# A change to a kernel

A Trainium2 kernel in Tile. Each change is traced through the code before it is run; then its result is given, and at the end why.

## The inputs

From the reference program:

~~~python
kernel_name = 'mk_seq_postln_d1_jaxref_r4_43dfb8'
~~~

The reference program's inputs, by name, type and shape:

~~~text
L0_attn_x: float32 [8, 1024, 256]
L0_attn_Wq: float32 [256, 1024]
L0_attn_bq: float32 [1024]
L0_attn_Wk: float32 [256, 1024]
L0_attn_bk: float32 [1024]
L0_attn_Wv: float32 [256, 1024]
L0_attn_bv: float32 [1024]
L0_attn_Wo: float32 [1024, 256]
L0_attn_bo: float32 [256]
L0_ffn_in_proj_w: float32 [768, 256]
L0_ffn_in_proj_b: float32 [768]
L0_ffn_out_proj_w: float32 [256, 256]
L0_ffn_out_proj_b: float32 [256]
L0_ffn_ln1_g: float32 [256]
L0_ffn_ln1_b: float32 [256]
L0_ffn_ln2_g: float32 [256]
L0_ffn_ln2_b: float32 [256]
L0_ffn_wg: float32 [256, 8]
L0_ffn_w1: float32 [8, 256, 1024]
L0_ffn_b1: float32 [8, 1024]
L0_ffn_w2: float32 [8, 1024, 256]
L0_ffn_b2: float32 [8, 256]
~~~

## The kernel

This version passes the check below. Parts that the changes do not touch are left out, as marked.

~~~python
from contextlib import ExitStack
import concourse.bass as bass
import concourse.tile as tile
from concourse import mybir
from concourse.masks import make_identity, make_upper_triangular
from concourse._compat import with_exitstack
FP = mybir.dt.float32
BF = mybir.dt.bfloat16
AF = mybir.ActivationFunctionType
ALU = mybir.AluOpType
AX = mybir.AxisListType
PSUM = bass.MemoryType.PSUM
P = 128
D = 256
DC = D // P
H1, C1 = 16, 64
HID = H1 * C1
L, N = 8, 1024
NT = L * N // P
NJ = N // P
E, FF = 8, 1024
FC = FF // P
CAP = L * N // E
EPS = 1e-5
MASKED = 1e30
@with_exitstack
def fused_kernel(ctx: ExitStack, tc: tile.TileContext, a: dict, out: bass.AP):
    nc = tc.nc
    const = ctx.enter_context(tc.tile_pool(name="const", bufs=1))
    small = ctx.enter_context(tc.tile_pool(name="small", bufs=4))
    ident = const.tile([P, P], FP, name="ident")
    make_identity(nc, ident)
    mhalf = const.tile([P, 1], FP, name="mhalf")
    nc.gpsimd.memset(mhalf, -0.5)
    dram = ctx.enter_context(tc.tile_pool(name="dram", bufs=1, space=bass.MemoryType.DRAM))
    x1_d = dram.tile([L * N, D], FP, name="x1_d")
    def norm_scalars(r):
        st = small.tile([P, 6], FP, name="st")
        nc.vector.bn_stats(out=st, in_=r)
        mv = small.tile([P, 2], FP, name="mv")
        nc.vector.bn_aggr(out=mv, in_=st)
        ve = small.tile([P, 1], FP, name="ve")
        nc.gpsimd.tensor_scalar(ve, mv[:, 1:2], EPS, None, ALU.add)
        rs = small.tile([P, 1], FP, name="rs")
        nc.gpsimd.tensor_tensor(rs, ve, mhalf, ALU.pow)
        return mv[:, 0:1], rs
    def normalise(o, r):
        mean, rs = norm_scalars(r)
        nc.vector.tensor_scalar(o, r, mean, rs, ALU.subtract, ALU.mult)
    phase_a(tc, a, ident, x1_d, norm_scalars)
    late = ctx.enter_context(tc.tile_pool(name="late", bufs=1))
    x1 = late.tile([P, NT, D], FP, name="x1")
    x1_v = x1_d.rearrange("(l j p) d -> p l j d", p=P, j=NJ)
    for j in range(NJ):
        nc.sync.dma_start(x1.rearrange("p (l j) d -> p l j d", j=NJ)[:, :, j, :], x1_v[:, :, j, :])
    y1 = late.tile([P, NT, D], FP, name="y1")
    w12 = late.tile([P, DC, E, D], FP, name="w12")
    b12 = late.tile([E, D], FP, name="b12")
    lg = late.tile([P, NT, E], FP, name="lg")
    phase_b(tc, a, ident, x1, y1, w12, b12, lg, normalise)
    phase_c(tc, a, ident, x1, y1, w12, b12, lg, normalise, out)
def phase_a(tc, a, ident, x1_d, norm_scalars):
    nc = tc.nc
    G = 4
    NR = 4
    with (
        tc.tile_pool(name="aw", bufs=1) as wp,
        tc.tile_pool(name="ax", bufs=2) as xp,
        tc.tile_pool(name="ae", bufs=8) as ep,
        tc.tile_pool(name="aone", bufs=1) as op,
        tc.tile_pool(name="apair", bufs=3, space=PSUM) as pq,
        tc.tile_pool(name="aps", bufs=1, space=PSUM) as pps,
        tc.manual_schedule(),
    ):
# ... lines 75 to 77 left out
        def load(t):
            xT = xp.tile([P, DC, P], FP, name="xT")
            nc.sync.dma_start(xT, xT_d[:, :, t * P : (t + 1) * P])
            xT_of[t] = xT
        load(0)
        w, bias = {}, {}
        for n in ("k", "v", "q"):
            w[n] = wp.tile([P, DC, HID], FP, name=f"w{n}")
            nc.sync.dma_start(w[n], a[f"W{n}"].rearrange("(c p) f -> p c f", p=P))
        for n in ("k", "q"):
            bias[n] = wp.tile([P, HID], FP, name=f"b{n}")
            nc.scalar.dma_start(bias[n], a[f"b{n}"].partition_broadcast(P))
        nc.vector.tensor_scalar(bias["q"], bias["q"], C1**-0.5, None, ALU.mult)
        bv = wp.tile([P, HID // P], FP, name="bv")
        nc.scalar.dma_start(bv, a["bv"].rearrange("(c p) -> p c", p=P), allow_slow_non_contiguous=True)
        wo = wp.tile([P, HID // P, D], FP, name="wo")
        nc.sync.dma_start(wo, a["Wo"].rearrange("(c p) d -> p c d", p=P))
        bo = wp.tile([P, D], FP, name="bo")
        nc.scalar.dma_start(bo, a["bo"].partition_broadcast(P))
        sel = wp.tile([P, 4, 32], BF, name="sel")
        late = wp.tile([P, 32], BF, name="late")
        scratch = ep.tile([P, 2, 512], FP, name="e")
# ... lines 100 to 108 left out
        HH = HID // 2
        lim = {}
        for n, big in (("hi", 3e38), ("lo", -3e38)):
            lim[n] = wp.tile([P, HH], FP, name=f"lim_{n}")
# ... lines 113 to 116 left out
        for i in range(2):
            R = wp.tile([P, 4, 8, C1], FP, name=f"R{i}")
            nc.vector.memset(R, 0.0)
            Rs.append(R)
            Lt = wp.tile([P, 16, 4, 32], FP, name=f"L{i}")
# ... lines 122 to 129 left out
            V = wp.tile([P, 2, H1, 4, 32], FP, name=f"V{i}")
# ... lines 131 to 134 left out
        nd = wp.tile([P, 2, HID], FP, name="nd")
        state = {}
        def proj_k(t, half):
            if half == 0:
                state["k", t] = xp.tile([P, HID], FP, name="k")
            k = state["k", t]
            cols = slice(half * 512, half * 512 + 512)
            ps = pps.tile([P, 512], FP, name="ps")
            for c in range(DC):
                nc.tensor.matmul(ps, xT_of[t][:, c, :], w["k"][:, c, cols], start=c == 0, stop=c == DC - 1)
            nc.vector.tensor_tensor(k[:, cols], ps, bias["k"][:, cols], ALU.add)
        def proj_v(t, half):
            if half == 0:
                state["vT", t] = op.tile([P, HID // P, P], FP, name="vT")
            vT = state["vT", t]
            ps = pps.tile([P, 512], FP, name="ps")
# ... lines 151 to 166 left out
        def spread_v(t, ww, part):
            src = state["vT", t].rearrange("p i (w u a b) -> p i w u a b", w=2, u=4, a=4)
            V = Vs[ww].rearrange("p j (i r) u (a b) -> p j i r u a b", r=2, a=4)
            for qd in (2 * part, 2 * part + 1):
                for aa in range(4):
                    nc.vector.tensor_copy(
                        V[32 * aa : 32 * aa + 32, qd % 2, :, qd // 2, :, aa, 0:4],
                        src[32 * qd : 32 * qd + 32, :, ww, :, aa, :],
                    )
        def proj_q(t, half):
            if half == 0:
                state["qm", t] = xp.tile([P, 2, HID], FP, name="qm")
            qm = state["qm", t]
            cols = slice(half * 512, half * 512 + 512)
            ps = pps.tile([P, 512], FP, name="ps")
            for c in range(DC):
                nc.tensor.matmul(ps, xT_of[t][:, c, :], w["q"][:, c, cols], start=c == 0, stop=c == DC - 1)
            nc.vector.scalar_tensor_tensor(
                qm[:, 0, cols], ps, C1**-0.5, bias["q"][:, cols], ALU.mult, ALU.add
            )
        def extrema(t, half):
            k = state["k", t]
            cols = slice(half * HH, half * HH + HH)
            hi = op.tile([P, HH], FP, name="hi")
            nc.vector.tensor_tensor_scan(hi, lim["hi"], k[:, cols], 0.0, ALU.min, ALU.max)
            lo = op.tile([P, HH], FP, name="lo")
            nc.vector.tensor_tensor_scan(lo, lim["lo"], k[:, cols], 0.0, ALU.max, ALU.min)
            state["hilo", t, half] = hi, lo
        def maxima(t, half):
            qm = state["qm", t]
            hi, lo = state["hilo", t, half]
            cols = slice(half * HH, half * HH + HH)
            nc.vector.tensor_tensor(hi, hi, qm[:, 0, cols], ALU.mult)
            nc.vector.tensor_tensor(lo, lo, qm[:, 0, cols], ALU.mult)
            nc.vector.tensor_tensor(qm[:, 1, cols], hi, lo, ALU.max)
        def build(t, r):
# ... lines 203 to 205 left out
            R = Rs[r % 2].rearrange("(x b s) c h i -> x b s c (h i)", b=4, s=2)
# ... lines 207 to 217 left out
        def scores(t, c, which):
            r = c // 2
            R, Lt = Rs[r % 2], Ls[r % 2]
            h0 = (c % 2) * G
            pair = [pq.tile([P, 2, 512], FP, name="pair") for _ in range(2)]
            bank = [pair[u // 2][:, u % 2, :] for u in range(4)]
            heads = range(2 * which, 2 * which + 2) if which < 2 else range(4)
            n = 64 if which < 2 else 32
            nb = 512 // n
            for u in range(4):
                pr = slice(32 * u, 32 * u + 32)
                nc.tensor.matmul(
                    bank[u].rearrange("p (n i) -> p n i", i=n)[:, :, 0:32],
                    sel[pr].rearrange("p a j -> p (a j)"),
                    late[pr, None, :].to_broadcast([32, nb, 32]),
                    start=True,
                    stop=False,
                    skip_group_check=True,
                )
            jb = 0 if which < 2 else 1
            for x, h in enumerate(heads):
                for u in range(4):
                    pr = slice(32 * u, 32 * u + 32)
                    nc.tensor.matmul(
                        bank[u][:, x * 4 * n : (x + 1) * 4 * n].rearrange("p (b i) -> p b i", i=n),
                        Lt[pr, 2 * (h0 + h) + jb].rearrange("p a j -> p (a j)"),
                        R[pr, :, h0 + h, 64 - n :],
                        start=False,
                        stop=x == len(heads) - 1,
                        skip_group_check=True,
                    )
            es = []
            for i in range(2):
                e = ep.tile([P, 2, 512], FP, name="e")
                nc.scalar.activation(e, pair[i], AF.Exp)
                es.append(e)
            state["e", t, c, which] = es
        def sums(t, c, which):
            ww = c // 4
            h0 = (c % 4) * G
            ps = pps.tile([P, 512], FP, name="sum")
# ... lines 259 to 280 left out
            if which == 0:
                state["S", t, c] = xp.tile([P, 4, G, C1], FP, name="S")
            S = state["S", t, c]
# ... lines 284 to 295 left out
        def divide(t, part):
            if part == 0:
                state["att", t] = op.tile([P, HID], FP, name="att")
            att = state["att", t]
            cols = slice(part * 256, part * 256 + 256)
            nc.vector.reciprocal(att[:, cols], nd[:, 1, cols])
            nc.vector.tensor_tensor(att[:, cols], att[:, cols], nd[:, 0, cols], ALU.mult)
        def store(t):
            nc.sync.dma_start(x1_d[t * P : (t + 1) * P, :], state["x1o", t])
        def turn(t, half):
            if half == 0:
                state["attT", t] = op.tile([P, HID // P, P], FP, name="attT")
            att, attT = state["att", t], state["attT", t]
            ps = pps.tile([P, 512], FP, name="ps")
            for i in range(4):
                c = 4 * half + i
                nc.tensor.transpose(ps[:, i * P : (i + 1) * P], att[:, c * P : (c + 1) * P], ident)
            nc.scalar.copy(attT[:, 4 * half : 4 * half + 4, :], ps)
        def residual(t):
            xr = xp.tile([P, D], FP, name="xr")
            nc.sync.dma_start(xr, x_d[:, t, :])
            state["xr", t] = xr
        def residual_bias(t):
            xr = state["xr", t]
            nc.vector.tensor_tensor(xr, xr, bo, ALU.add)
        def output(t, half):
            attT = state["attT", t]
            if half == 0:
                state["po", t] = pps.tile([P, 512], FP, name="ps")
            ps = state["po", t]
            for c in range(4 * half, 4 * half + 4):
                nc.tensor.matmul(
                    ps[:, :D], attT[:, c, :], wo[:, c, :], start=c == 0, stop=c == HID // P - 1
                )
            if half == 1:
                r = op.tile([P, D], FP, name="r")
                nc.vector.tensor_tensor(r, ps[:, :D], state["xr", t], ALU.add)
                state["r", t] = r, norm_scalars(r)
        def normal(t):
            r, (mean, rs) = state["r", t]
            o = xp.tile([P, D], FP, name="x1o")
            nc.vector.tensor_scalar(o, r, mean, rs, ALU.subtract, ALU.mult)
            state["x1o", t] = o
        between = {
            0: ("+", proj_k, 0), 1: ("+", proj_k, 1), 2: ("+", proj_q, 0), 3: ("+", proj_q, 1),
            4: ("+", proj_v, 0), 5: ("+", proj_v, 1), 6: ("-", output, 0), 7: ("-", output, 1),
        }
        after = {4: ("-", turn, 0), 5: ("-", turn, 1)}
        fill_a = {
            0: [("", spread_v, 1, 0)],
            2: [("--", normal)],
            1: [("-", divide, 2)],
            3: [("+", extrema, 0)],
            4: [("+", maxima, 0), ("-", residual)],
            5: [("+", maxima, 1), ("-", residual_bias)],
            6: [("+", spread_v, 0, 0)],
            7: [("", divide, 0)],
# ... lines 353 to 359 left out
        }
        def side(t, job):
            if job is None:
                return
            which, fn, *args = job
            tt = t + {"+": 1, "": 0, "-": -1, "--": -2}[which]
            if 0 <= tt < NT:
                fn(tt, *args)
# ... lines 368 to 371 left out
        for half in range(2):
# ... lines 373 to 379 left out
        before = None
        for t in range(NT + 1):
            live, more = t < NT, t + 1 < NT
            for c in range(8):
# ... lines 384 to 407 left out
                side(t, after.get(c))
        normal(NT - 1)
        store(NT - 1)
def phase_b(tc, a, ident, x1, y1, w12, b12, lg, normalise):
    nc = tc.nc
    HW = 64
    B = P // L
    with (
        tc.tile_pool(name="bw", bufs=1) as wp,
        tc.tile_pool(name="bbig", bufs=1) as bp,
        tc.tile_pool(name="bwork", bufs=2) as kp,
        tc.tile_pool(name="bexp", bufs=2) as ep,
        tc.tile_pool(name="bp2", bufs=2, space=PSUM) as p2,
        tc.tile_pool(name="bp1", bufs=2, space=PSUM) as p1,
    ):
        wi = wp.tile([P, DC, 3 * D], FP, name="wi")
        nc.sync.dma_start(wi, a["in_wT"].rearrange("(c p) f -> p c f", p=P))
        bqk = wp.tile([P, 4], FP, name="bqk")
        nc.sync.dma_start(bqk, a["in_b_qk"].rearrange("(c p) -> p c", p=P))
        nc.vector.tensor_scalar(bqk[:, 0:2], bqk[:, 0:2], HW**-0.5, None, ALU.mult)
        wout = wp.tile([P, DC, D], FP, name="wout")
        nc.sync.dma_start(wout, a["out_wT"].rearrange("(c p) f -> p c f", p=P))
        rows = {}
        for n in ("in_b_v", "out_b", "ln1_g", "ln1_b"):
            rows[n] = wp.tile([P, D], FP, name=f"row_{n}")
            nc.scalar.dma_start(rows[n], a[n].partition_broadcast(P))
        wg = wp.tile([P, DC, E], FP, name="wg")
        nc.sync.dma_start(wg, a["wg"].rearrange("(c p) e -> p c e", p=P))
        nc.sync.dma_start(b12, a["b2"])
        b1r = wp.tile([P, FC, E], FP, name="b1r")
        nc.sync.dma_start(b1r, a["b1T"].rearrange("(c p) e -> p c e", p=P))
        b1z = wp.tile([P, FC, E, E], FP, name="b1z")
        nc.gpsimd.memset(b1z, 0.0)
        nc.vector.tensor_copy(
            b1z.rearrange("p c e f -> p c (e f)")[:, :, 0 : E * E : E + 1], b1r
        )
        rep = wp.tile([B, P], FP, name="rep")
        nc.vector.tensor_copy(
            rep.rearrange("p (l n) -> p l n", n=B),
            ident[0:B, None, 0:B].to_broadcast([B, L, B]),
        )
        mask = wp.tile([P, P], FP, name="mask")
        pm = p2.tile([P, 512], FP, name="ps")
        nc.tensor.matmul(pm[:, :P], rep, rep, start=True, stop=True)
        nc.vector.tensor_scalar(mask, pm[:, :P], -1.0, MASKED, ALU.add, ALU.mult)
        def expert(e):
            pw = [p1.tile([P, 512], FP, name=f"sc{d}") for d in range(DC)]
            for piece in range(4):
                f0 = piece * 2 * P
                w1 = ep.tile([P, 2, D], FP, name="w1")
                nc.sync.dma_start(
                    w1, a["w1T"][e, f0 : f0 + 2 * P, :].rearrange("(c p) d -> p c d", p=P)
                )
                w2 = ep.tile([P, 2, D], FP, name="w2")
                nc.sync.dma_start(
                    w2, a["w2"][e, f0 : f0 + 2 * P, :].rearrange("(c p) d -> p c d", p=P)
                )
                for i in range(2):
                    fc = piece * 2 + i
                    for d in range(DC):
                        nc.tensor.matmul(
                            pw[d][:, :D],
                            w1[:, i, d * P : (d + 1) * P],
                            w2[:, i, :],
                            start=fc == 0,
                            stop=fc == FC - 1,
                        )
                    pbi = p2.tile([P, 512], FP, name="ps")
                    nc.tensor.matmul(pbi[0:E, :D], b1z[:, fc, e, :], w2[:, i, :], start=True, stop=True)
                    nc.vector.tensor_tensor(b12, pbi[0:E, :D], b12, ALU.add)
            for d in range(DC):
                nc.scalar.copy(w12[:, d, e, :], pw[d][:, :D])
        def block(c, i, qc, kc, x1T, oT):
            cols = slice(i * P, (i + 1) * P)
            pv = p2.tile([P, 512], FP, name="ps")
            for d in range(DC):
                nc.tensor.matmul(
                    pv[:, :P],
                    x1T[:, d, cols],
                    wi[:, d, 2 * D + c * P : 2 * D + (c + 1) * P],
                    start=d == 0,
                    stop=d == DC - 1,
                )
            v = kp.tile([P, P], FP, name="v")
            nc.vector.tensor_tensor(v, pv[:, :P], rows["in_b_v"][:, c * P : (c + 1) * P], ALU.add)
            s = kp.tile([P, 2, P], FP, name="s")
            for h in range(2):
                pr = slice(h * HW, (h + 1) * HW)
                pss = p1.tile([P, 512], FP, name=f"sc{h}")
                nc.tensor.matmul(
                    pss[:, :P], qc[pr, cols], kc[pr, cols], start=True, stop=True
                )
                nc.vector.tensor_tensor(s[:, h, :], pss[:, :P], mask, ALU.add)
            mx = kp.tile([P, 2], FP, name="mx")
            nc.vector.tensor_reduce(mx, s, AX.X, ALU.max)
            nc.vector.tensor_tensor(s, s, mx[:, :, None].to_broadcast([P, 2, P]), ALU.subtract)
            nc.scalar.activation(s, s, AF.Exp)
            sm = kp.tile([P, 2], FP, name="sm")
            nc.vector.tensor_reduce(sm, s, AX.X, ALU.add)
            nc.vector.reciprocal(sm, sm)
            nc.vector.tensor_tensor(s, s, sm[:, :, None].to_broadcast([P, 2, P]), ALU.mult)
            pt = p2.tile([P, 512], FP, name="ps")
            for h in range(2):
                nc.tensor.transpose(pt[:, h * P : (h + 1) * P], s[:, h, :], ident)
            sT = kp.tile([P, 2 * P], FP, name="sT")
            nc.scalar.copy(sT, pt[:, : 2 * P])
            po = p2.tile([P, 512], FP, name="po")
            nc.tensor.matmul(po[:, : 2 * P], v, sT, start=True, stop=True)
            for h in range(2):
                pr = slice(h * HW, (h + 1) * HW)
                nc.scalar.copy(
                    oT[pr, c, :, i * B : (i + 1) * B],
                    po[pr, h * P : (h + 1) * P].rearrange("p (l n) -> p l n", n=B),
                )
        def finish(j, l, oT):
            t = l * NJ + j
            xb = kp.tile([P, D], FP, name="xb")
            nc.gpsimd.tensor_tensor(xb, x1[:, t, :], rows["out_b"], ALU.add)
            ps = p2.tile([P, 512], FP, name="ps")
            for c in range(DC):
                nc.tensor.matmul(
                    ps[:, :D], oT[:, c, l, :], wout[:, c, :], start=c == 0, stop=c == DC - 1
                )
            r = kp.tile([P, D], FP, name="r")
            nc.vector.tensor_tensor(r, ps[:, :D], xb, ALU.add)
            y = y1[:, t, :]
            normalise(y, r)
            nc.gpsimd.tensor_tensor(y, y, rows["ln1_g"], ALU.mult)
            nc.gpsimd.tensor_tensor(y, y, rows["ln1_b"], ALU.add)
            pt = p2.tile([P, 512], FP, name="ps")
            for c in range(DC):
                nc.tensor.transpose(pt[:, c * P : (c + 1) * P], y[:, c * P : (c + 1) * P], ident)
            yT = kp.tile([P, D], FP, name="yT")
            nc.scalar.copy(yT, pt[:, :D])
            pl = p2.tile([P, 512], FP, name="po")
            for c in range(DC):
                nc.tensor.matmul(
                    pl[:, :E], yT[:, c * P : (c + 1) * P], wg[:, c, :], start=c == 0, stop=c == DC - 1
                )
            nc.vector.tensor_copy(lg[:, t, :], pl[:, :E])
        for j in range(NJ):
            x1T = bp.tile([P, DC, N], FP, name="x1T")
            x1T5 = x1T.rearrange("p c (b l n) -> p c b l n", l=L, n=B)
            for l0 in range(0, L, 2):
                pt = p2.tile([P, 512], FP, name="ps")
                for l in range(2):
                    for c in range(DC):
                        n = 2 * l + c
                        nc.tensor.transpose(
                            pt[:, n * P : (n + 1) * P],
                            x1[:, (l0 + l) * NJ + j, c * P : (c + 1) * P],
                            ident,
                        )
                for l in range(2):
                    nc.scalar.copy(
                        x1T5[:, :, :, l0 + l, :],
                        pt[:, l * D : (l + 1) * D].rearrange("p (c b n) -> p c b n", c=DC, n=B),
                    )
            oT = bp.tile([P, DC, L, P], FP, name="oT")
            for c in range(DC):
                qc = bp.tile([P, N], FP, name="qc")
                kc = bp.tile([P, N], FP, name="kc")
                for which, dst, scale in ((0, qc, HW**-0.5), (1, kc, 1.0)):
                    ch = which * DC + c
                    for half in range(2):
                        cols = slice(half * 512, half * 512 + 512)
                        ps = p2.tile([P, 512], FP, name="ps")
                        for d in range(DC):
                            nc.tensor.matmul(
                                ps,
                                wi[:, d, ch * P : (ch + 1) * P],
                                x1T[:, d, cols],
                                start=d == 0,
                                stop=d == DC - 1,
                            )
                        nc.scalar.activation(
                            dst[:, cols],
                            ps,
                            AF.Identity,
                            bias=bqk[:, ch : ch + 1],
                            scale=scale,
                        )
                for i in range(P // B):
                    block(c, i, qc, kc, x1T, oT)
            expert(j)
            for l in range(L):
                finish(j, l, oT)
def phase_c(tc, a, ident, x1, y1, w12, b12, lg, normalise, out):
    nc = tc.nc
    with (
        tc.tile_pool(name="cone", bufs=1) as op,
        tc.tile_pool(name="cwork", bufs=3) as kp,
        tc.tile_pool(name="cp", bufs=4, space=PSUM) as pp,
        tc.tile_pool(name="cps", bufs=2, space=PSUM) as p2,
    ):
        rows = {}
        for n in ("ln2_g", "ln2_b"):
            rows[n] = op.tile([P, D], FP, name=f"row_{n}")
            nc.scalar.dma_start(rows[n], a[n].partition_broadcast(P))
        ones = op.tile([P, P], FP, name="ones")
        nc.gpsimd.memset(ones, 1.0)
        before = op.tile([P, P], FP, name="before")
        make_upper_triangular(nc, before, val=1.0, diag=False)
        rank = op.tile([P, E], FP, name="rank")
        for e in range(E):
            nc.gpsimd.memset(rank[:, e : e + 1], float(E - e))
        ALL = [P, NT, E]
        def over_experts(v):
            return v[:, :, None].to_broadcast(ALL)
        red = op.tile([P, NT], FP, name="red")
# ... lines 618 to 623 left out
        gate = op.tile([P, NT], FP, name="gate")
        nc.vector.tensor_reduce(gate, lg, AX.X, ALU.max)
        rank_all = rank[:, None, :].to_broadcast(ALL)
        hot = op.tile(ALL, FP, name="hot")
# ... lines 628 to 631 left out
        p_in = pp.tile([P, 512], FP, name="ps")
        nc.tensor.matmul(p_in, before, hot, start=True, stop=True)
        p_tot = pp.tile([P, 512], FP, name="ps")
        nc.tensor.matmul(p_tot, ones, hot, start=True, stop=True)
        tot = op.tile(ALL, FP, name="tot")
        nc.vector.tensor_copy(tot, p_tot)
        run = [op.tile(ALL, FP, name=f"run{i}") for i in range(2)]
# ... lines 639 to 647 left out
        nc.vector.tensor_scalar(loc, loc, float(CAP), None, ALU.is_lt)
        nc.vector.tensor_tensor(loc, loc, hot, ALU.mult)
        wgt = op.tile(ALL, FP, name="wgt")
        nc.vector.tensor_tensor(wgt, loc, over_experts(gate), ALU.mult)
        out_d = out.rearrange("(t p) d -> p t d", p=P)
        for t in range(NT):
            y = y1[:, t, :]
            pt = p2.tile([P, 512], FP, name="pt")
            for c in range(DC):
                nc.tensor.transpose(pt[:, c * P : (c + 1) * P], y[:, c * P : (c + 1) * P], ident)
            nc.tensor.transpose(pt[0:E, D : D + P], wgt[:, t, :], ident)
            yT = kp.tile([P, D], FP, name="yT")
            nc.scalar.copy(yT, pt[:, :D])
            wT = kp.tile([E, P], FP, name="wT")
            nc.scalar.copy(wT, pt[0:E, D : D + P])
            pb = p2.tile([P, 512], FP, name="pb")
            nc.tensor.matmul(pb[:, :D], wT, b12, start=True, stop=True)
            acc = kp.tile([P, D], FP, name="acc")
            nc.vector.tensor_tensor(acc, pb[:, :D], y, ALU.add)
            for e in range(0, E, 2):
                ps = pp.tile([P, 512], FP, name="ps")
# ... lines 669 to 680 left out
            y2 = kp.tile([P, D], FP, name="y2")
            normalise(y2, acc)
            nc.gpsimd.tensor_tensor(y2, y2, rows["ln2_g"], ALU.mult)
            nc.gpsimd.tensor_tensor(y2, y2, rows["ln2_b"], ALU.add)
            nc.gpsimd.tensor_tensor(y2, y2, x1[:, t, :], ALU.add)
            o = kp.tile([P, D], FP, name="o")
            normalise(o, y2)
            nc.sync.dma_start(out_d[:, t, :], o)
def kernel(**inputs):
    import numpy as np
    import concourse.bacc as bacc
    from concourse.bass_utils import run_bass_kernel_spmd as run
    v = {n: np.asarray(x) for n, x in inputs.items()}
    at = {n[len("L0_attn_") :]: x for n, x in v.items() if n.startswith("L0_attn_")}
# ... lines 695 to 717 left out
    aps = {
        n[len("in_") :]: nc.dram_tensor(n, w.shape, mybir.dt.from_np(w.dtype), kind="ExternalInput").ap()
        for n, w in arrays.items()
    }
    out = nc.dram_tensor("out", (L * N, D), FP, kind="ExternalOutput").ap()
# ... lines 723 to 727 left out
~~~

## The check

Each version is built for the chip and then run in the instruction-level simulator with its race detector on. The run must end, and the outputs must be finite and agree with the reference within bounds. A version can fail by a data race, a semaphore race, a deadlock, NaN or inf, wrong values, a read of memory that it has not written, or a refusal by the build. The simulator fills memory that was never written with NaN and refuses most reads of bytes that still belong to an earlier tile. Tile gives a tile its slot at its first write; tiles of one tag take their slots in the order in which the code first writes them, while other ready work may be reordered; a deadlock over slots is found when the kernel is built.

## Change 1, to the kernel above

~~~diff
--- before.py
+++ after.py
@@ -34,6 +34,7 @@
     nc.gpsimd.memset(mhalf, -0.5)
     dram = ctx.enter_context(tc.tile_pool(name="dram", bufs=1, space=bass.MemoryType.DRAM))
     x1_d = dram.tile([L * N, D], FP, name="x1_d")
+    y1_d = dram.tile([L * N, D], FP, name="y1_d")
     def norm_scalars(r):
         st = small.tile([P, 6], FP, name="st")
         nc.vector.bn_stats(out=st, in_=r)
@@ -49,16 +50,11 @@
         nc.vector.tensor_scalar(o, r, mean, rs, ALU.subtract, ALU.mult)
     phase_a(tc, a, ident, x1_d, norm_scalars)
     late = ctx.enter_context(tc.tile_pool(name="late", bufs=1))
-    x1 = late.tile([P, NT, D], FP, name="x1")
-    x1_v = x1_d.rearrange("(l j p) d -> p l j d", p=P, j=NJ)
-    for j in range(NJ):
-        nc.sync.dma_start(x1.rearrange("p (l j) d -> p l j d", j=NJ)[:, :, j, :], x1_v[:, :, j, :])
-    y1 = late.tile([P, NT, D], FP, name="y1")
     w12 = late.tile([P, DC, E, D], FP, name="w12")
     b12 = late.tile([E, D], FP, name="b12")
     lg = late.tile([P, NT, E], FP, name="lg")
-    phase_b(tc, a, ident, x1, y1, w12, b12, lg, normalise)
-    phase_c(tc, a, ident, x1, y1, w12, b12, lg, normalise, out)
+    phase_b(tc, a, ident, x1_d, y1_d, w12, b12, lg, norm_scalars)
+    phase_c(tc, a, ident, x1_d, y1_d, w12, b12, lg, normalise, out)
 def phase_a(tc, a, ident, x1_d, norm_scalars):
     nc = tc.nc
     G = 4
@@ -343,10 +339,10 @@
         after = {4: ("-", turn, 0), 5: ("-", turn, 1)}
         fill_a = {
             0: [("", spread_v, 1, 0)],
-            2: [("--", normal)],
+            2: [("--", normal), ("-", residual)],
             1: [("-", divide, 2)],
             3: [("+", extrema, 0)],
-            4: [("+", maxima, 0), ("-", residual)],
+            4: [("+", maxima, 0)],
             5: [("+", maxima, 1), ("-", residual_bias)],
             6: [("+", spread_v, 0, 0)],
             7: [("", divide, 0)],
@@ -408,29 +404,31 @@
                 side(t, after.get(c))
         normal(NT - 1)
         store(NT - 1)
-def phase_b(tc, a, ident, x1, y1, w12, b12, lg, normalise):
+def phase_b(tc, a, ident, x1_d, y1_d, w12, b12, lg, norm_scalars):
     nc = tc.nc
     HW = 64
     B = P // L
+    NB = P // B
     with (
         tc.tile_pool(name="bw", bufs=1) as wp,
-        tc.tile_pool(name="bbig", bufs=1) as bp,
+        tc.tile_pool(name="bgroup", bufs=2) as gp,
+        tc.tile_pool(name="bx", bufs=3) as xp,
         tc.tile_pool(name="bwork", bufs=2) as kp,
-        tc.tile_pool(name="bexp", bufs=2) as ep,
-        tc.tile_pool(name="bp2", bufs=2, space=PSUM) as p2,
-        tc.tile_pool(name="bp1", bufs=2, space=PSUM) as p1,
+        tc.tile_pool(name="bps", bufs=1, space=PSUM) as p1,
+        tc.tile_pool(name="bfill", bufs=2, space=PSUM) as pf,
+        tc.manual_schedule(),
     ):
         wi = wp.tile([P, DC, 3 * D], FP, name="wi")
-        nc.sync.dma_start(wi, a["in_wT"].rearrange("(c p) f -> p c f", p=P))
+        nc.scalar.dma_start(wi, a["in_wT"].rearrange("(c p) f -> p c f", p=P))
         bqk = wp.tile([P, 4], FP, name="bqk")
-        nc.sync.dma_start(bqk, a["in_b_qk"].rearrange("(c p) -> p c", p=P))
+        nc.scalar.dma_start(bqk, a["in_b_qk"].rearrange("(c p) -> p c", p=P))
         nc.vector.tensor_scalar(bqk[:, 0:2], bqk[:, 0:2], HW**-0.5, None, ALU.mult)
-        wout = wp.tile([P, DC, D], FP, name="wout")
-        nc.sync.dma_start(wout, a["out_wT"].rearrange("(c p) f -> p c f", p=P))
         rows = {}
         for n in ("in_b_v", "out_b", "ln1_g", "ln1_b"):
             rows[n] = wp.tile([P, D], FP, name=f"row_{n}")
             nc.scalar.dma_start(rows[n], a[n].partition_broadcast(P))
+        wout = wp.tile([P, DC, D], FP, name="wout")
+        nc.sync.dma_start(wout, a["out_wT"].rearrange("(c p) f -> p c f", p=P))
         wg = wp.tile([P, DC, E], FP, name="wg")
         nc.sync.dma_start(wg, a["wg"].rearrange("(c p) e -> p c e", p=P))
         nc.sync.dma_start(b12, a["b2"])
@@ -438,161 +436,309 @@
         nc.sync.dma_start(b1r, a["b1T"].rearrange("(c p) e -> p c e", p=P))
         b1z = wp.tile([P, FC, E, E], FP, name="b1z")
         nc.gpsimd.memset(b1z, 0.0)
-        nc.vector.tensor_copy(
-            b1z.rearrange("p c e f -> p c (e f)")[:, :, 0 : E * E : E + 1], b1r
-        )
-        rep = wp.tile([B, P], FP, name="rep")
-        nc.vector.tensor_copy(
-            rep.rearrange("p (l n) -> p l n", n=B),
-            ident[0:B, None, 0:B].to_broadcast([B, L, B]),
-        )
-        mask = wp.tile([P, P], FP, name="mask")
-        pm = p2.tile([P, 512], FP, name="ps")
-        nc.tensor.matmul(pm[:, :P], rep, rep, start=True, stop=True)
-        nc.vector.tensor_scalar(mask, pm[:, :P], -1.0, MASKED, ALU.add, ALU.mult)
-        def expert(e):
-            pw = [p1.tile([P, 512], FP, name=f"sc{d}") for d in range(DC)]
-            for piece in range(4):
-                f0 = piece * 2 * P
-                w1 = ep.tile([P, 2, D], FP, name="w1")
-                nc.sync.dma_start(
-                    w1, a["w1T"][e, f0 : f0 + 2 * P, :].rearrange("(c p) d -> p c d", p=P)
+        nc.gpsimd.tensor_copy(b1z.rearrange("p c e f -> p c (e f)")[:, :, 0 : E * E : E + 1], b1r)
+        rep = wp.tile([P, L, B], BF, name="rep")
+        other = wp.tile([P, L, B], BF, name="other")
+        nc.vector.memset(rep, 0.0)
+        nc.vector.memset(other, 0.0)
+        for h in range(2):
+            r = slice(h * HW, h * HW + B)
+            nc.vector.tensor_copy(rep[r], ident[r, None, r].to_broadcast([B, L, B]))
+            nc.vector.tensor_scalar(other[r], rep[r], -1.0, MASKED, ALU.add, ALU.mult)
+        pb = p1.tile([E, D], FP, name="pb")
+        G = {}
+        x1_v = x1_d.rearrange("(l j p) d -> j p l d", p=P, j=NJ)
+        y1_v = y1_d.rearrange("(l j p) d -> j p l d", p=P, j=NJ)
+        def load_x(j):
+            G["x", j] = xp.tile([P, L, D], FP, name="x")
+            nc.sync.dma_start(G["x", j], x1_v[j])
+        def turn_x(j, l0):
+            if l0 == 0:
+                G["xT", j] = wp.tile([P, DC, NB, L, B], FP, name="xT")
+                G["qk", j] = gp.tile([P, DC, 2, N], FP, name="qk")
+                G["v", j] = gp.tile([P, NB, D], FP, name="v")
+            ps = pf.tile([P, 512], FP, name="fill")
+            for l in range(2):
+                for c in range(DC):
+                    n = 2 * l + c
+                    nc.tensor.transpose(
+                        ps[:, n * P : (n + 1) * P], G["x", j][:, l0 + l, c * P : (c + 1) * P], ident
+                    )
+            for l in range(2):
+                nc.vector.tensor_copy(
+                    G["xT", j][:, :, :, l0 + l, :],
+                    ps[:, l * D : (l + 1) * D].rearrange("p (c b n) -> p c b n", c=DC, n=B),
                 )
-                w2 = ep.tile([P, 2, D], FP, name="w2")
-                nc.sync.dma_start(
-                    w2, a["w2"][e, f0 : f0 + 2 * P, :].rearrange("(c p) d -> p c d", p=P)
-                )
-                for i in range(2):
-                    fc = piece * 2 + i
-                    for d in range(DC):
-                        nc.tensor.matmul(
-                            pw[d][:, :D],
-                            w1[:, i, d * P : (d + 1) * P],
-                            w2[:, i, :],
-                            start=fc == 0,
-                            stop=fc == FC - 1,
-                        )
-                    pbi = p2.tile([P, 512], FP, name="ps")
-                    nc.tensor.matmul(pbi[0:E, :D], b1z[:, fc, e, :], w2[:, i, :], start=True, stop=True)
-                    nc.vector.tensor_tensor(b12, pbi[0:E, :D], b12, ALU.add)
-            for d in range(DC):
-                nc.scalar.copy(w12[:, d, e, :], pw[d][:, :D])
-        def block(c, i, qc, kc, x1T, oT):
-            cols = slice(i * P, (i + 1) * P)
-            pv = p2.tile([P, 512], FP, name="ps")
+        def project_qk(j, c, which, half):
+            xT = G["xT", j].rearrange("p c b l n -> p c (b l n)")
+            cols = slice(half * 512, half * 512 + 512)
+            ch = which * DC + c
+            ps = pf.tile([P, 512], FP, name="fill")
             for d in range(DC):
                 nc.tensor.matmul(
-                    pv[:, :P],
-                    x1T[:, d, cols],
-                    wi[:, d, 2 * D + c * P : 2 * D + (c + 1) * P],
-                    start=d == 0,
-                    stop=d == DC - 1,
+                    ps, wi[:, d, ch * P : (ch + 1) * P], xT[:, d, cols], start=d == 0, stop=d == DC - 1
                 )
-            v = kp.tile([P, P], FP, name="v")
-            nc.vector.tensor_tensor(v, pv[:, :P], rows["in_b_v"][:, c * P : (c + 1) * P], ALU.add)
-            s = kp.tile([P, 2, P], FP, name="s")
+            nc.scalar.activation(
+                G["qk", j][:, c, which, cols],
+                ps,
+                AF.Identity,
+                bias=bqk[:, ch : ch + 1],
+                scale=1.0 if which else HW**-0.5,
+            )
+        def project_v(j, b0):
+            xT = G["xT", j].rearrange("p c b l n -> p c b (l n)")
+            ps = pf.tile([P, 512], FP, name="fill")
+            for b in range(2):
+                for d in range(DC):
+                    nc.tensor.matmul(
+                        ps[:, b * D : (b + 1) * D],
+                        xT[:, d, b0 + b, :],
+                        wi[:, d, 2 * D :],
+                        start=d == 0,
+                        stop=d == DC - 1,
+                    )
+            nc.vector.tensor_tensor(
+                G["v", j][:, b0 : b0 + 2, :],
+                ps.rearrange("p (b d) -> p b d", b=2),
+                rows["in_b_v"][:, None, :].to_broadcast([P, 2, D]),
+                ALU.add,
+            )
+        def scores(j, c, ib):
+            qk = G["qk", j]
+            sc = p1.tile([P, 2, 512], FP, name="sc")
+            prs = [slice(h * HW, (h + 1) * HW) for h in range(2)]
             for h in range(2):
-                pr = slice(h * HW, (h + 1) * HW)
-                pss = p1.tile([P, 512], FP, name=f"sc{h}")
                 nc.tensor.matmul(
-                    pss[:, :P], qc[pr, cols], kc[pr, cols], start=True, stop=True
+                    sc[:, h, :].rearrange("p (b k) -> p b k", b=4),
+                    rep[prs[h]].rearrange("p l n -> p (l n)"),
+                    other[prs[h]].rearrange("p l n -> p (l n)")[:, None, :].to_broadcast([HW, 4, P]),
+                    start=True,
+                    stop=False,
+                    skip_group_check=True,
                 )
-                nc.vector.tensor_tensor(s[:, h, :], pss[:, :P], mask, ALU.add)
-            mx = kp.tile([P, 2], FP, name="mx")
-            nc.vector.tensor_reduce(mx, s, AX.X, ALU.max)
-            nc.vector.tensor_tensor(s, s, mx[:, :, None].to_broadcast([P, 2, P]), ALU.subtract)
-            nc.scalar.activation(s, s, AF.Exp)
-            sm = kp.tile([P, 2], FP, name="sm")
-            nc.vector.tensor_reduce(sm, s, AX.X, ALU.add)
+            for b in range(4):
+                cols = slice((4 * ib + b) * P, (4 * ib + b + 1) * P)
+                for h in range(2):
+                    nc.tensor.matmul(
+                        sc[:, h, b * P : (b + 1) * P],
+                        qk[prs[h], c, 0, cols],
+                        qk[prs[h], c, 1, cols],
+                        start=False,
+                        stop=b == 3,
+                        skip_group_check=True,
+                    )
+            mx = kp.tile([P, 8], FP, name="mx")
+            nc.vector.tensor_reduce(mx, sc.rearrange("p h (b k) -> p (h b) k", b=4), AX.X, ALU.max)
+            nc.vector.tensor_scalar(mx, mx, -1.0, None, ALU.mult)
+            s = kp.tile([P, 8, P], FP, name="s")
+            sm = kp.tile([P, 8], FP, name="sm")
+            return sc, mx, s, sm
+        def weights(state, half):
+            sc, mx, s, sm = state
+            for g in range(4 * half, 4 * half + 4):
+                nc.scalar.activation(
+                    s[:, g, :],
+                    sc[:, g // 4, (g % 4) * P : (g % 4 + 1) * P],
+                    AF.Exp,
+                    bias=mx[:, g : g + 1],
+                    accum_out=sm[:, g : g + 1],
+                )
+        def normed(state):
+            sc, mx, s, sm = state
             nc.vector.reciprocal(sm, sm)
-            nc.vector.tensor_tensor(s, s, sm[:, :, None].to_broadcast([P, 2, P]), ALU.mult)
-            pt = p2.tile([P, 512], FP, name="ps")
-            for h in range(2):
-                nc.tensor.transpose(pt[:, h * P : (h + 1) * P], s[:, h, :], ident)
-            sT = kp.tile([P, 2 * P], FP, name="sT")
-            nc.scalar.copy(sT, pt[:, : 2 * P])
-            po = p2.tile([P, 512], FP, name="po")
-            nc.tensor.matmul(po[:, : 2 * P], v, sT, start=True, stop=True)
-            for h in range(2):
-                pr = slice(h * HW, (h + 1) * HW)
-                nc.scalar.copy(
-                    oT[pr, c, :, i * B : (i + 1) * B],
-                    po[pr, h * P : (h + 1) * P].rearrange("p (l n) -> p l n", n=B),
+            nc.vector.tensor_tensor(s, s, sm[:, :, None].to_broadcast([P, 8, P]), ALU.mult)
+        def turn_s(state):
+            s = state[2]
+            pt = p1.tile([P, 2, 512], FP, name="pt")
+            for g in range(8):
+                nc.tensor.transpose(pt[:, g // 4, (g % 4) * P : (g % 4 + 1) * P], s[:, g, :], ident)
+            sT = kp.tile([P, 8, P], FP, name="sT")
+            nc.scalar.copy(sT, pt)
+            return sT
+        def weighted(j, c, ib, sT):
+            if c == 0 and ib == 0:
+                G["oT", j] = gp.tile([P, DC, L, P], FP, name="oT")
+            ps = pf.tile([P, 512], FP, name="fill")
+            for b in range(4):
+                for h in range(2):
+                    ch = (2 * c + h) * HW
+                    nc.tensor.matmul(
+                        ps[h * HW : (h + 1) * HW, b * P : (b + 1) * P],
+                        G["v", j][:, 4 * ib + b, ch : ch + HW],
+                        sT[:, 4 * h + b, :],
+                        start=True,
+                        stop=True,
+                        skip_group_check=True,
+                    )
+            nc.scalar.copy(
+                G["oT", j][:, c, :, 64 * ib : 64 * ib + 64].rearrange("p l (b n) -> p b l n", n=B),
+                ps.rearrange("p (b l n) -> p b l n", b=4, n=B),
+            )
+        def residual(j, l0):
+            xb = kp.tile([P, 2, D], FP, name="xb")
+            nc.gpsimd.tensor_tensor(
+                xb, G["x", j][:, l0 : l0 + 2, :], rows["out_b"][:, None, :].to_broadcast([P, 2, D]), ALU.add
+            )
+            return xb
+        def output(j, l0):
+            xb = residual(j, l0)
+            ps = pf.tile([P, 512], FP, name="fill")
+            for l in range(2):
+                for c in range(DC):
+                    nc.tensor.matmul(
+                        ps[:, l * D : (l + 1) * D],
+                        G["oT", j][:, c, l0 + l, :],
+                        wout[:, c, :],
+                        start=c == 0,
+                        stop=c == DC - 1,
+                    )
+            r = kp.tile([P, 2, D], FP, name="r")
+            nc.vector.tensor_tensor(r, ps.rearrange("p (l d) -> p l d", l=2), xb, ALU.add)
+            G["r", j, l0] = r, [norm_scalars(r[:, l, :]) for l in range(2)]
+        def normal(j, l0):
+            r, sc = G["r", j, l0]
+            y = kp.tile([P, 2, D], FP, name="y")
+            G["y", j, l0] = y
+            for l in range(2):
+                nc.vector.tensor_scalar(y[:, l, :], r[:, l, :], sc[l][0], sc[l][1], ALU.subtract, ALU.mult)
+            for n, op in (("ln1_g", ALU.mult), ("ln1_b", ALU.add)):
+                nc.gpsimd.tensor_tensor(y, y, rows[n][:, None, :].to_broadcast([P, 2, D]), op)
+            nc.sync.dma_start(y1_v[j][:, l0 : l0 + 2, :], y)
+        def turn_y(j, l0):
+            y = G["y", j, l0]
+            ps = pf.tile([P, 512], FP, name="fill")
+            for l in range(2):
+                for c in range(DC):
+                    n = 2 * l + c
+                    nc.tensor.transpose(
+                        ps[:, n * P : (n + 1) * P], y[:, l, c * P : (c + 1) * P], ident
+                    )
+            yT = kp.tile([P, 4, P], FP, name="yT")
+            nc.scalar.copy(yT, ps)
+            G["yT", j, l0] = yT
+        def logits(j, l0):
+            yT = G["yT", j, l0]
+            ps = pf.tile([P, 512], FP, name="fill")
+            for l in range(2):
+                for c in range(DC):
+                    nc.tensor.matmul(
+                        ps[:, l * E : (l + 1) * E],
+                        yT[:, 2 * l + c, :],
+                        wg[:, c, :],
+                        start=c == 0,
+                        stop=c == DC - 1,
+                    )
+            nc.vector.tensor_copy(lg.rearrange("p (l j) e -> p l j e", j=NJ)[:, l0 : l0 + 2, j, :], ps[:, : 2 * E].rearrange("p (l e) -> p l e", l=2))
+        def load_expert(e, piece):
+            f0 = piece * 2 * P
+            w1 = kp.tile([P, 2, D], FP, name="w1")
+            nc.sync.dma_start(w1, a["w1T"][e, f0 : f0 + 2 * P, :].rearrange("(c p) d -> p c d", p=P))
+            w2 = kp.tile([P, 2, D], FP, name="w2")
+            nc.sync.dma_start(w2, a["w2"][e, f0 : f0 + 2 * P, :].rearrange("(c p) d -> p c d", p=P))
+            G["we", e, piece] = w1, w2
+        def expert(e, piece):
+            w1, w2 = G["we", e, piece]
+            if piece == 0:
+                G["pw", e] = p1.tile([P, 512], FP, name="pw")
+            pw = G["pw", e]
+            for i in range(2):
+                fc = piece * 2 + i
+                for d in range(DC):
+                    nc.tensor.matmul(
+                        pw[:, d * D : (d + 1) * D],
+                        w1[:, i, d * P : (d + 1) * P],
+                        w2[:, i, :],
+                        start=fc == 0 and d == 0,
+                        stop=fc == FC - 1,
+                        skip_group_check=True,
+                    )
+                nc.tensor.matmul(
+                    pb,
+                    b1z[:, fc, e, :],
+                    w2[:, i, :],
+                    start=e == 0 and fc == 0,
+                    stop=e == E - 1 and fc == FC - 1,
+                    skip_group_check=True,
                 )
-        def finish(j, l, oT):
-            t = l * NJ + j
-            xb = kp.tile([P, D], FP, name="xb")
-            nc.gpsimd.tensor_tensor(xb, x1[:, t, :], rows["out_b"], ALU.add)
-            ps = p2.tile([P, 512], FP, name="ps")
-            for c in range(DC):
-                nc.tensor.matmul(
-                    ps[:, :D], oT[:, c, l, :], wout[:, c, :], start=c == 0, stop=c == DC - 1
-                )
-            r = kp.tile([P, D], FP, name="r")
-            nc.vector.tensor_tensor(r, ps[:, :D], xb, ALU.add)
-            y = y1[:, t, :]
-            normalise(y, r)
-            nc.gpsimd.tensor_tensor(y, y, rows["ln1_g"], ALU.mult)
-            nc.gpsimd.tensor_tensor(y, y, rows["ln1_b"], ALU.add)
-            pt = p2.tile([P, 512], FP, name="ps")
-            for c in range(DC):
-                nc.tensor.transpose(pt[:, c * P : (c + 1) * P], y[:, c * P : (c + 1) * P], ident)
-            yT = kp.tile([P, D], FP, name="yT")
-            nc.scalar.copy(yT, pt[:, :D])
-            pl = p2.tile([P, 512], FP, name="po")
-            for c in range(DC):
-                nc.tensor.matmul(
-                    pl[:, :E], yT[:, c * P : (c + 1) * P], wg[:, c, :], start=c == 0, stop=c == DC - 1
-                )
-            nc.vector.tensor_copy(lg[:, t, :], pl[:, :E])
-        for j in range(NJ):
-            x1T = bp.tile([P, DC, N], FP, name="x1T")
-            x1T5 = x1T.rearrange("p c (b l n) -> p c b l n", l=L, n=B)
-            for l0 in range(0, L, 2):
-                pt = p2.tile([P, 512], FP, name="ps")
-                for l in range(2):
-                    for c in range(DC):
-                        n = 2 * l + c
-                        nc.tensor.transpose(
-                            pt[:, n * P : (n + 1) * P],
-                            x1[:, (l0 + l) * NJ + j, c * P : (c + 1) * P],
-                            ident,
-                        )
-                for l in range(2):
-                    nc.scalar.copy(
-                        x1T5[:, :, :, l0 + l, :],
-                        pt[:, l * D : (l + 1) * D].rearrange("p (c b n) -> p c b n", c=DC, n=B),
-                    )
-            oT = bp.tile([P, DC, L, P], FP, name="oT")
-            for c in range(DC):
-                qc = bp.tile([P, N], FP, name="qc")
-                kc = bp.tile([P, N], FP, name="kc")
-                for which, dst, scale in ((0, qc, HW**-0.5), (1, kc, 1.0)):
-                    ch = which * DC + c
-                    for half in range(2):
-                        cols = slice(half * 512, half * 512 + 512)
-                        ps = p2.tile([P, 512], FP, name="ps")
-                        for d in range(DC):
-                            nc.tensor.matmul(
-                                ps,
-                                wi[:, d, ch * P : (ch + 1) * P],
-                                x1T[:, d, cols],
-                                start=d == 0,
-                                stop=d == DC - 1,
-                            )
-                        nc.scalar.activation(
-                            dst[:, cols],
-                            ps,
-                            AF.Identity,
-                            bias=bqk[:, ch : ch + 1],
-                            scale=scale,
-                        )
-                for i in range(P // B):
-                    block(c, i, qc, kc, x1T, oT)
-            expert(j)
-            for l in range(L):
-                finish(j, l, oT)
-def phase_c(tc, a, ident, x1, y1, w12, b12, lg, normalise, out):
+            if piece == 3:
+                nc.scalar.copy(w12[:, :, e, :], pw.rearrange("p (c d) -> p c d", c=DC))
+                if e == E - 1:
+                    nc.vector.tensor_tensor(b12, pb, b12, ALU.add)
+        def fills(j):
+            o = [[], [], [], []]
+            nxt, prv = j + 1, j - 1
+            N = nxt < NJ
+            O = prv >= 0
+            X = 0 <= j < NJ
+            def put(part, ok, fn, *args):
+                if ok:
+                    o[part].append((fn, *args))
+            put(0, O, output, prv, 0)
+            put(0, N, turn_x, nxt, 0)
+            put(0, N, turn_x, nxt, 2)
+            put(0, O, output, prv, 2)
+            put(0, O, normal, prv, 0)
+            put(0, N, turn_x, nxt, 4)
+            put(0, N, turn_x, nxt, 6)
+            put(0, X, expert, j, 0)
+            put(0, N, project_qk, nxt, 0, 0, 0)
+            put(1, O, normal, prv, 2)
+            put(1, O, turn_y, prv, 0)
+            put(1, O, output, prv, 4)
+            put(1, N, project_qk, nxt, 0, 0, 1)
+            put(1, O, logits, prv, 0)
+            put(1, O, normal, prv, 4)
+            put(1, O, turn_y, prv, 2)
+            put(1, X, expert, j, 1)
+            put(1, N, project_v, nxt, 0)
+            put(1, O, logits, prv, 2)
+            put(1, N, project_qk, nxt, 0, 1, 0)
+            put(2, O, turn_y, prv, 4)
+            put(2, O, output, prv, 6)
+            put(2, N, project_qk, nxt, 0, 1, 1)
+            put(2, O, logits, prv, 4)
+            put(2, O, normal, prv, 6)
+            put(2, X, expert, j, 2)
+            put(2, N, project_v, nxt, 2)
+            put(2, N, project_qk, nxt, 1, 0, 0)
+            put(2, N, project_v, nxt, 4)
+            put(3, O, turn_y, prv, 6)
+            put(3, N, project_qk, nxt, 1, 0, 1)
+            put(3, N, project_v, nxt, 6)
+            put(3, O, logits, prv, 6)
+            put(3, X, expert, j, 3)
+            put(3, N, project_qk, nxt, 1, 1, 0)
+            put(3, N, project_qk, nxt, 1, 1, 1)
+            return o
+        for j in range(-1, NJ + 1):
+            if j < 0:
+                load_x(0)
+                load_x(1)
+            parts = fills(j)
+            for n in range(4):
+                work = list(parts[n])
+                def some(k):
+                    for _ in range(k):
+                        if work:
+                            fn, *args = work.pop(0)
+                            fn(*args)
+                if 0 <= j < NJ:
+                    load_expert(j, n)
+                    c, ib = divmod(n, 2)
+                    st = scores(j, c, ib)
+                    some(1)
+                    weights(st, 0)
+                    some(1)
+                    weights(st, 1)
+                    normed(st)
+                    some(3)
+                    sT = turn_s(st)
+                    some(1)
+                    weighted(j, c, ib, sT)
+                some(len(work))
+                if n == 2 and 0 <= j and j + 2 < NJ:
+                    load_x(j + 2)
+def phase_c(tc, a, ident, x1_d, y1_d, w12, b12, lg, normalise, out):
     nc = tc.nc
     with (
         tc.tile_pool(name="cone", bufs=1) as op,
@@ -651,7 +797,10 @@
         nc.vector.tensor_tensor(wgt, loc, over_experts(gate), ALU.mult)
         out_d = out.rearrange("(t p) d -> p t d", p=P)
         for t in range(NT):
-            y = y1[:, t, :]
+            y = kp.tile([P, D], FP, name="y")
+            nc.sync.dma_start(y, y1_d[t * P : (t + 1) * P, :])
+            x1 = kp.tile([P, D], FP, name="x1")
+            nc.sync.dma_start(x1, x1_d[t * P : (t + 1) * P, :])
             pt = p2.tile([P, 512], FP, name="pt")
             for c in range(DC):
                 nc.tensor.transpose(pt[:, c * P : (c + 1) * P], y[:, c * P : (c + 1) * P], ident)
@@ -682,7 +831,7 @@
             normalise(y2, acc)
             nc.gpsimd.tensor_tensor(y2, y2, rows["ln2_g"], ALU.mult)
             nc.gpsimd.tensor_tensor(y2, y2, rows["ln2_b"], ALU.add)
-            nc.gpsimd.tensor_tensor(y2, y2, x1[:, t, :], ALU.add)
+            nc.gpsimd.tensor_tensor(y2, y2, x1, ALU.add)
             o = kp.tile([P, D], FP, name="o")
             normalise(o, y2)
             nc.sync.dma_start(out_d[:, t, :], o)
~~~

### Trace

**Step 1. Hunks in order.**
- `fused_kernel`: adds the DRAM tile `y1_d`. It drops the SBUF tiles `x1` and `y1`, and `phase_b` and `phase_c` now get DRAM handles. `phase_b` gets `norm_scalars`.
- `phase_a`: `residual` for t-1 moves from slot 4 to slot 2 of `fill_a` (tag `xr`, sync queue).
- `phase_b` pools: `bgroup` 2, `bx` 3, `bwork` 2; PSUM `bps` 1 and `bfill` 2; `manual_schedule`.
- `phase_b` setup: some loads move to the scalar queue; `rep` and `other` are bf16 [P, 8, 16]; the PSUM tile `pb` is held for the whole phase.
- `phase_b` body: `x`, `xT`, `qk`, `v`, `oT`, the masked scores `sc`, `pt`, `pw`, `fill`, and a software pipeline over j = -1..8.
- `phase_c`: per-t loads of `y` and `x1` from DRAM, tags in `cwork`.

**Step 2. Does the memory fit?** PSUM: `pb` 1 bank, `sc` 2, `pt` 2, `pw` 1, `fill` 2×1. That is 8 of 8 banks, so it fits exactly. SBUF per partition:
- late: 16384+1024+2048, about 19 KiB.
- bw: `wi` 6144, `wout` 2048, rows 4096, `b1z` 2048, `xT` 8192 and small ones, about 23 KiB.
- bgroup: 2×(16384+8192+8192) = 64 KiB.
- bx: 24 KiB.
- bwork: about 2×20.1 KiB.

The sum is near 171 KiB, against about 208 KiB usable. There is no refusal for space.

**Step 3. `phase_a`: is `xr` written before it is read?** `residual(t-1)` runs at c=2, `residual_bias` at c=5, and `output` half 1 at c=7. The tag has two slots, and the tile at t-1 takes the slot of t-3, whose reader `output(t-3, 1)` was issued long before. The earlier load keeps its order with its consumers.

**Step 4. Does the mask give the right values?** Both tiles are zeroed. Then `rep[r]` is filled for r = 0:16 and 64:80 from `ident[r, None, r]`, which is the diagonal block in both cases. So rep[n,(l,q)] = 1 when n = q. `other` is (rep-1)·1e30, thus 0 or -1e30. The product over 64 partitions picks other[q mod 16, k]: 0 for the same n, -1e30 otherwise. Rows beyond the 16 are 0·0. Both values survive bf16 in magnitude, and the zero is exact. The old mask was the same matrix.

**Step 5. Accumulation in `sc`.** The mask matmul writes all 512 columns of bank h with `start=True`. Then four matmuls with `start=False` add 128 columns each. All bits are set by the first, so they add. Row tile 0 (partitions 0–63) writes bank 0 and row tile 64 writes bank 1. The Trainium skill's page on PSUM forbids two row tiles in one bank at once, and here `sc[:, h, :]` separates them.

**Step 6. `pw`: is half d=1 ever cleared?** `start=fc == 0 and d == 0` is true only for the first matmul of an expert. It spans 128 partitions, so it clears the bits of the whole bank, both halves. The first d=1 matmul finds clear bits and overwrites; later ones add. That is the single-`first_mm` idiom of the Trainium skill's PSUM page, with disjoint columns. `pb` starts once at e=0, fc=0 and receives 64 matmuls in total. Each `b1z[:, fc, e, :]` has only column e non-zero, so row e gets its own sum. `b12 = pb + b12` is read after e=7, piece 3, with only one PSUM input.

**Step 7. Starts inside a shared `fill` bank.** `project_v`, `output` and `logits` complete the group in one half before the next half's start clears bits; the data stay. In `weighted` each of the eight matmuls is a whole group (K=128), into partitions 0–63 or 64–127. Different column tiles may share a bank, and nothing accumulates afterwards.

**Step 8. Index layouts.** `xT` is [c, b, l, n] with columns b·128+l·16+n, and `turn_x` copies the transposed 128 columns as (b n), 8×16. The score block 4·ib+b covers columns (4·ib+b)·128 onward. Group g = 4h+b is used by `mx`, `s` and `sm`, by `sc[:, g // 4, ...]`, and by `sT[:, 4 * h + b, :]`. The `v` channels (2c+h)·64 match head h of chunk c. `oT` columns 64·ib+16b+n are right. `lg` is written at l·8+j. In `fills`, `N = nxt < NJ` is local to that function; `turn_x` still sees N = 1024.

**Step 9. Softmax.** `mx` is negated and used as the bias, so exp(sc - max); masked entries go to 0. `accum_out` writes each `sm` column before `normed` takes the reciprocal. `sm` has no memset, and the Trainium skill describes the accumulator output as adding the results along the free dimension, not reading a seed from the destination.

**Step 10. Slots of `x`.** j=-1 loads x0 and x1. j=0 part 2 loads x2 into the third slot. j=1 part 2 loads x3 over x0; the last reader of x0 is `residual` within `output(0, 6)`, placed in part 2 and run by its second `some(1)`, before the load. j=5 loads x7, and nothing more is loaded after that. `turn_x(j+1)` at j finds its tile loaded.

**Step 11. Other slots in program order.** `xT` (one slot): the last readers for j are in part 3 of trip j-1, and the next writer is in part 0 of trip j. `qk` and `v`: j and j+1 are live, two slots. `oT`: j-1 and j, two slots. `r`: output 0, output 2, normal 0, normal 2, then output 4, normal 4, output 6: at most two live. `mv` and `rs` (four slots): outputs 0 and 2 use all four, and output 4 follows both normals. `y`: `turn_y(0)` precedes `normal(4)`, and `turn_y(2)` precedes `normal(6)`. `yT` is consumed before the next two. `w1`/`w2`: loaded and used in the same part. Every slot's last reader is issued before the next writer, so in-order queues give no cycle. Trip 8 has X and N false and only drains j=7.

**Step 12. DRAM round trip.** `normal` stores rows (l·8+j)·128+p of `y1_d` for every j and l. `phase_c` reads t·128.. after all of it; `y1_d` is a Tile tile, so its accesses are tracked as those of `x1_d` are. The tags `y` and `x1` in `cwork` have their own slots.

**Step 13. Operand legality.** gpsimd touches only SBUF (`xb`, `y`, `b1z` among others). Scalar and vector writes to PSUM: none. The copy of `pt` [P,2,512] into `sT` [P,8,128] has equal counts, contiguous on both sides. The unflagged `bqk` load only changes queue.

**Step 14. Omitted lines.** kernel, the body of phase_c, proj_v and sums are partly unseen; nothing is assumed about them.

**Step 15. Weighing.** No fault stands. The riskiest access is the reload of `x` into a reused slot while `residual` still needs the old tile. It is closed by the second `some(1)` of part 2, which runs `output(0, 6)` before `if n == 2 and 0 <= j and j + 2 < NJ`. Some risk remains in the exact PSUM fit and in builder rules not printed. The forecast is a pass.

Verdict before the run: it passes the check (chance of passing: 84 in 100).

### Result

The version passed the check. It also gave the right result on a Trainium2 chip.

## Why change 1 passed

A near version deadlocked:

~~~text
DeadlockException: Deadlock detected!
Tile x_70162 (needed by I-70163, InstDMACopy from kernel.py::454) is waiting for a slot of tag 'x' (without tag= or offset=, a tile's tag is its name) of pool 'bx' (bufs=3); all of that tag's slots are held by x_69751, x_69753, x_69842.
If the tiles on a line above must be live at the same time, raise bufs= for their tag or give some of them another tag.
  line 870, in kernel: with tile.TileContext(nc) as tc:
~~~

From that version to this one:

~~~diff
--- before.py
+++ after.py
@@ -712,7 +712,7 @@
             return o
         for j in range(-1, NJ + 1):
-            if j + 2 < NJ:
-                for n in ((0, 1) if j < 0 else (j + 2,)):
-                    load_x(n)
+            if j < 0:
+                load_x(0)
+                load_x(1)
             parts = fills(j)
             for n in range(4):
@@ -737,4 +737,6 @@
                     weighted(j, c, ib, sT)
                 some(len(work))
+                if n == 2 and 0 <= j and j + 2 < NJ:
+                    load_x(j + 2)
 def phase_c(tc, a, ident, x1_d, y1_d, w12, b12, lg, normalise, out):
     nc = tc.nc
~~~

The place that could most easily break is the third slot of tag `x` in pool `bx` (`bufs=3`). `load_x(0)` and `load_x(1)` run at j = -1, and x2 is loaded in trip 0. Loading x3 needs the slot of x0. The last reader of x0 is `residual` inside `output(0, 6)`, which `fills(1)` places by `put(2, O, output, prv, 6)` in part 2 of trip 1. The printed version drains the rest of that part with `some(len(work))` and only then runs `if n == 2 and 0 <= j and j + 2 < NJ:` and `load_x(j + 2)`. Three groups are live at most, and every release precedes the load that needs it.

The near version called `load_x(n)` for `j + 2` at the top of trip j. In trip 1 it asked for x3 before `output(0, 0)` to `output(0, 6)` had been written, with x0, x1 and x2 held. The message fits: a DMA copy waits for a slot of `x`, and three tiles hold the tag; the close numbers x_69751 and x_69753 are likely x0 and x1, and x_69842 likely x2.

The deciding rule comes from the message together with code order: under `tc.manual_schedule()` the last reader of the oldest tile must be written before the load that reuses its slot, if that reader also waits, directly or through other queues, for work written behind the load on the load's queue. That fault stopped the build, so that version reached no chip.

The trace in hindsight. The forecast was right. Step 10 decided it: it placed the last reader of x0 in `output(0, 6)`, part 2 of trip 1, before the load of x3, and step 15 named that reload as the riskiest access. The near version failed on exactly this. Recounting gives 8 of 8 PSUM banks, 64 matmuls into `pb`, about 171 KiB of SBUF and x7 loaded at j = 5, as the trace has them. The pass settles the two doubts left in step 15, the exact PSUM fit and unprinted builder rules. Step 9 rests on the skill's account of the accumulator output rather than on a printed line, and the result agrees with it. Step 14 leaves the omitted lines of `phase_c` and `kernel` open without guessing.

To carry over. When a prefetch is added to a software pipeline under a manual schedule, find the last reader of the tile whose slot the load reuses, including readers deferred to the next trip, and check that the code writes that reader before the load.
